# A change to a kernel

A Trainium2 kernel in raw Bass. Each change is traced through the code before it is run; then its result is given, and at the end why.

## The inputs

From the reference program:

~~~python
kernel_name = 'mk_conv_seq_d2_conv_nhwc768_r2_0c302d'
_drawn_inputs = setup_inputs
def setup_inputs(seed: int=0):
    np.random.seed(seed)
    _w = jnp.asarray
    def _rec_inputs():
        import jax
        import jax.numpy as jnp
        _gk = jax.random.key(seed)
        x = -2.692e-05 + 0.9999 * jax.random.normal(jax.random.fold_in(_gk, 1), (4, 45, 90, 384), jnp.float32)
        return x
    x = _rec_inputs()
    def _L0_conv_setup():
        import jax, jax.numpy as jnp
        import numpy as np
        NUM_BLOCKS = 8
        BLOCK = 48
        FACTOR = 1
        LAM = 0.01
        FRAC = 1.0
        SCALE = 0.02
        def _softshrink(v, lam):
            return jnp.where(v > lam, v - lam, jnp.where(v < -lam, v + lam, 0.0))
        key = jax.random.key(seed)
        k1, k2, k3, k4, k5 = jax.random.split(key, 5)
        B, H, W, C = (4, 45, 90, 384)
        x = jax.random.normal(k1, (B, H, W, C), jnp.float32)
        w1 = SCALE * jax.random.normal(k2, (2, NUM_BLOCKS, BLOCK, BLOCK * FACTOR), jnp.float32)
        b1 = SCALE * jax.random.normal(k3, (2, NUM_BLOCKS, BLOCK * FACTOR), jnp.float32)
        w2 = SCALE * jax.random.normal(k4, (2, NUM_BLOCKS, BLOCK * FACTOR, BLOCK), jnp.float32)
        b2 = SCALE * jax.random.normal(k5, (2, NUM_BLOCKS, BLOCK), jnp.float32)
        return {'x': x, 'w1': w1, 'b1': b1, 'w2': w2, 'b2': b2}
    _L0_conv_all = _L0_conv_setup()
    _L0_conv_in = {k: v for k, v in _L0_conv_all.items() if k in ('w1', 'b1', 'w2', 'b2')}
    del _L0_conv_all
    def _L1_conv_setup():
        import jax, jax.numpy as jnp
        import numpy as np
        NUM_BLOCKS = 8
        SPARSITY = 0.01
        HARD_FRAC = 1.0
        HSF = 1
        SCALE = 0.02
        def _softshrink(v, lam):
            return jnp.sign(v) * jnp.maximum(jnp.abs(v) - lam, 0.0)
        key = jax.random.key(seed)
        ks = jax.random.split(key, 5)
        B, H, W, C = (4, 45, 90, 384)
        nb, bs = (NUM_BLOCKS, C // NUM_BLOCKS)
        x = jax.random.normal(ks[0], (B, H, W, C), jnp.float32)
        w1 = SCALE * jax.random.normal(ks[1], (2, nb, bs, bs * HSF), jnp.float32)
        b1 = SCALE * jax.random.normal(ks[2], (2, nb, bs * HSF), jnp.float32)
        w2 = SCALE * jax.random.normal(ks[3], (2, nb, bs * HSF, bs), jnp.float32)
        b2 = SCALE * jax.random.normal(ks[4], (2, nb, bs), jnp.float32)
        return {'x': x, 'w1': w1, 'b1': b1, 'w2': w2, 'b2': b2}
    _L1_conv_all = _L1_conv_setup()
    _L1_conv_in = {k: v for k, v in _L1_conv_all.items() if k in ('w1', 'b1', 'w2', 'b2')}
    del _L1_conv_all
    return {'x': x, 'L0_conv_w1': _L0_conv_in['w1'], 'L0_conv_b1': _L0_conv_in['b1'], 'L0_conv_w2': _L0_conv_in['w2'], 'L0_conv_b2': _L0_conv_in['b2'], 'L1_conv_w1': _L1_conv_in['w1'], 'L1_conv_b1': _L1_conv_in['b1'], 'L1_conv_w2': _L1_conv_in['w2'], 'L1_conv_b2': _L1_conv_in['b2']}
def setup_inputs(seed=0):
    import zlib
    import numpy as np
    out = dict(_drawn_inputs(seed))
    spreads = {}
    factors = {'L0_conv_w1': 8.0,
     'L0_conv_b1': 8.0,
     'L0_conv_w2': 8.0,
     'L0_conv_b2': 8.0,
     'L1_conv_w1': 4.64,
     'L1_conv_b1': 8.0,
     'L1_conv_w2': 3.845,
     'L1_conv_b2': 3.753}
    for name, (base, spread) in spreads.items():
        noise = np.random.default_rng([zlib.crc32(name.encode()), seed]).standard_normal(out[name].shape)
        drawn = base * np.exp(spread * noise) if base else spread * noise
        out[name] = jnp.asarray(drawn.astype(out[name].dtype))
    for name, factor in factors.items():
        out[name] = (out[name] * factor).astype(out[name].dtype)
    return out
~~~

## The kernel

This version passes the check below. Parts that the changes do not touch are left out, as marked.

~~~python
from contextlib import ExitStack
import numpy as np
import concourse.bass as bass
from concourse import mybir
F32 = mybir.dt.float32
F32R = mybir.dt.float32r
ALU = mybir.AluOpType
ACT = mybir.ActivationFunctionType
B, H, W, C = 4, 45, 90, 384
KW = (H // 2 + 1)
KWP = KW + 1
BS = 48
NBLK = C // BS
LAM = 0.01
HH = H // 2 + 1
T2 = 64
PR = T2 + H
SUBS = 2
ITERS = B // SUBS
STEPK = 4
# ... lines 21 to 31 stand in the diff
    norm = 1 / np.sqrt(H * W)
    live = (kw < KW)
    parts = {}
    def put(name, rows):
        full = np.zeros((128, rows.shape[1]))
# ... lines 37 to 52 left out
    both = np.zeros((PR, 2 * H))
# ... lines 54 to 57 left out
        rows = np.stack([np.cos(aw.T) * weight[:, None], sign * np.sin(aw.T) * weight[:, None]], 1).reshape(2 * KWP, W)
        put(name, np.concatenate([rows, rows], 0))
    put("ident", np.eye(128))
    sign = np.ones((128, 1))
    sign[BS:2 * BS] = -1
    put("sign", sign)
    at, where = 0, {}
    for name, a in parts.items():
# ... lines 66 to 71 stand in the diff
        sb = lambda name, shape, dt=F32: ctx.enter_context(nc.sbuf_tensor(name, shape, dt))
        sem = lambda name: ctx.enter_context(nc.semaphore(name))
        scr_f = [nc.dram_tensor(f"scr_f{s}", (H, 2 * KWP, C), F32, kind="Internal").ap() for s in range(SUBS)]
        scr_i = [[nc.dram_tensor(f"scr_i{l}{s}", (2, 2 * KWP, (HH, H)[l], C), F32, kind="Internal").ap()
                  for s in range(SUBS)] for l in range(2)]
        img = [sb(f"img{s}", [128, H, C]) for s in range(SUBS)]
        cst = sb("cst", [128, const.shape[1]])
        K = {n: cst[:, a:a + m] for n, (a, m) in where.items()}
        iw_hi = {n: sb(f"{n}_hi", [128, W], F32R) for n in ("w_pos", "w_neg", "w_one")}
# ... lines 81 to 96 stand in the diff
        img_clr = [sem(f"img{s}_cleared") for s in range(SUBS)]
        ps_clr, wfix = sem("psum_cleared"), sem("weights_cleared")
# ... lines 99 to 105 stand in the diff
                                               "b_act", "b_dve", "c_act", "c_dve", "d_clip", "d_ss", "t_act", "t_dve",
# ... lines 107 to 131 stand in the diff
            return [2 * j, 2 * j + 1][: H - 2 * j]
        def dve_copy(dst, src):
            return nc.vector.tensor_copy(dst, src)
        def dve_relu(dst, src):
            return nc.vector.tensor_scalar(dst, src, 0.0, None, ALU.max)
        def dve_mid(dve, l, s, it):
            m, nb = mid[l], (2, 4)[l]
            def d_ss(n):
                for q in range(nb):
                    dve.wait_ge(m["d_clip"], n * nb + q + 1)
# ... lines 142 to 149 left out
            def e_lo(n):
                for q in range(nb):
                    dve.wait_ge(m["e_hi"], n * nb + q + 1)
                    rows = (T2 + 2 * HH, 2 * H)[l]
                    nc.vector.tensor_tensor(et[0:rows, q % 2, 1, :], ps[0:rows, 4 + q, 0:C],
                                            et[0:rows, q % 2, 0, :].bitcast(F32), ALU.subtract).then_inc(m["e_lo"], 1)
            def first(i):
                n = mid_count(it, s, i)
                for q in range(1, nb, 2):
                    a_copy(dve, dve_copy, l, n, q, "a_dve")
                for q in range(1, nb, 2):
                    b_copy(dve, dve_copy, l, n, q, "b_dve")
                for q in range(1, nb, 2):
                    c_relu(dve, dve_relu, l, n, q, "c_dve")
            def rest(i):
                n = mid_count(it, s, i)
                d_ss(n)
# ... lines 167 to 173 stand in the diff
                d_ss(o)
                for q in range(1, nb, 2):
                    b_copy(dve, dve_copy, l, n, q, "b_dve")
                for q in range(1, nb, 2):
                    t_copy(dve, dve_copy, l, o, q, "t_dve")
                for q in range(1, nb, 2):
# ... lines 180 to 194 stand in the diff
                nc.vector.tensor_copy(dst, src).then_inc(fw_dve, 1)
        def a_copy(eng, copy, l, n, q, done):
            nb = (2, 4)[l]
            eng.wait_ge(mid[l]["a_mm"], n * nb + q + 1)
            if l == 0:
                dst, src = z[0:PR, q, 0:C], ps[0:PR, q, 0:C]
            else:
                dst = z[0:PR, q // 2, :].rearrange("p (b r c) -> p b r c", r=2, c=BS)[:, :, q % 2, :]
                src = ps[0:PR, q, 0:C].rearrange("p (b c) -> p b c", c=BS)
            copy(dst, src).then_inc(mid[l][done], 1)
        def b_copy(eng, copy, l, n, q, done):
            nb = (2, 4)[l]
            eng.wait_ge(mid[l]["b_mm"], n * nb + q + 1)
            pair, b0, bank = (q, 0, 2 + q) if l == 0 else (q // 2, 4 * (q % 2), q)
            dst = xt[0:2 * BS, b0:b0 + 4, pair * 2 * H:(pair + 1) * 2 * H].rearrange("p b (k m) -> p b k m", k=2)
            src = ps[0:2 * BS, bank, :].rearrange("p (b k m) -> p b k m", b=4, k=2)[:, :, :, 0:H]
            copy(dst, src).then_inc(mid[l][done], 1)
        def c_relu(eng, relu, l, n, q, done):
            nb = (2, 4)[l]
            eng.wait_ge(mid[l]["c_mm"], n * nb + q + 1)
            dst = o1[0:2 * BS, 2 * q:2 * q + 2, :].rearrange("p b n -> p (b n)")
            relu(dst, ps[0:2 * BS, q, 0:2 * NM]).then_inc(mid[l][done], 1)
        def t_copy(eng, copy, l, n, q, done):
            nb = (2, 4)[l]
            eng.wait_ge(mid[l]["t_mm"], n * nb + q + 1)
            if l == 0:
                dst, src = spec[0:PR, q, :], ps[0:PR, 6 + q, 0:C]
            else:
                dst = spec[0:PR, q, :].rearrange("p (b c) -> p b c", c=BS)
                src = ps[0:PR, 4 + q, :].rearrange("p (b c) -> p b c", c=T2)[:, :, 0:BS]
            copy(dst, src).then_inc(mid[l][done], 1)
        def act_copy(dst, src):
# ... lines 227 to 329 stand in the diff
            clears += [(grow[T2:128, :, :], 0.0), (jring[2 * BS:128, :, :].bitcast(F32), 0.0), (ss[:, :, :, :], 0.0),
                       (xt[2 * BS:2 * BS + 1, :, :], 1.0), (o1[2 * BS:2 * BS + 1, :, :], 1.0)]
            for n, (t, v) in enumerate(clears):
                nc.gpsimd.memset(t, v).then_inc(wfix, 1)
                pool.wait_ge(wfix, n + 1)
# ... lines 335 to 364 stand in the diff
            act.wait_ge(wfix, 4)
            n = 2 * BS
            for t, a, b in ((w1[0], l0_w1, l0_b1), (w2[0], l0_w2, l0_b2)):
                for j in range(2):
# ... lines 369 to 371 left out
            for t, a, b in ((w1[1], l1_w1, l1_b1), (w2[1], l1_w2, l1_b2)):
                for i in range(2):
                    for o in range(2):
                        act.dma_start(t[i * BS:(i + 1) * BS, :, o * BS:(o + 1) * BS],
                                      a[i ^ o].rearrange("n i o -> i n o")).then_inc(w_ld, 16)
                for o in range(2):
# ... lines 378 to 390 stand in the diff
            for k in range(NXC):
                nc.vector.memset(img[0][T2:128, k * XCH:(k + 1) * XCH, :], 0.0).then_inc(img_clr[0], 1)
            dve.wait_ge(c_ld, 16)
            for n in iw_hi:
                nc.vector.tensor_copy(iw_hi[n][:, :], K[n]).then_inc(w_ok, 1)
            dve.wait_ge(w_ld, 16 * 18)
            dve.wait_ge(w_ok, 3)
            for n in iw_hi:
                nc.vector.tensor_tensor(iw_lo[n][:, :], K[n], iw_hi[n][:, :].bitcast(F32), ALU.subtract).then_inc(w_ok, 1)
            for t in (w1[1], w2[1]):
                v = t[0:2 * BS, :, 0:BS]
                nc.vector.tensor_scalar(v, v, K["sign"][0:2 * BS, :], None, ALU.mult).then_inc(w_ok, 1)
            for t in w2:
# ... lines 404 to 421 stand in the diff
                                y, p = img[s][0:W, hs[0]:hs[1] + 1:hs[1] - hs[0], :], ps[0:W, bank:bank + 2, 0:C]
                            nc.vector.tensor_tensor(y, p, y, ALU.add).then_inc(iw_add, 1)
        @block.tensor
        def _(pe):
            mm = nc.tensor.matmul
# ... lines 427 to 475 stand in the diff
                            last = mm(ps[t * T2:t * T2 + H, q, 0:C], K[name], grow[:, 2 * pair + t, :], start=True, stop=True)
                        last.then_inc(m["a_mm"], 1)
                def b_transpose(n):
                    for q in range(nb):
                        pair, b0, bank = (q, 0, 2 + q) if l == 0 else (q // 2, 4 * (q % 2), q)
                        if l == 0:
                            pe.wait_ge(m[("a_act", "a_dve")[q]], n + 1)
                        elif q % 2 == 0:
                            pe.wait_ge(m["a_act"], n * 2 + pair + 1)
# ... lines 485 to 488 left out
                        last.then_inc(m["b_mm"], 1)
                def c_block(n):
                    pe.wait_ge(m["b_act"], (n + 1) * half)
                    pe.wait_ge(m["b_dve"], (n + 1) * half)
                    for q in range(nb):
# ... lines 494 to 503 stand in the diff
                                last = mm(ps[0:2 * BS, 4 + q, r * NM:(r + 1) * NM], w2[0][:, 2 * q + r, :], o1[:, 2 * q + r, :], start=True, stop=True)
                            else:
                                for t in range(2):
                                    last = mm(ps[t * T2:t * T2 + BS, 4 + q, r * NM:(r + 1) * NM],
                                              w2[1][:, 2 * q + t, r * BS:(r + 1) * BS], o1[:, 2 * q + t, :], start=True, stop=True)
                        last.then_inc(m["d_mm"], 1)
                def t_transpose(n):
                    pe.wait_ge(m["d_ss"], (n + 1) * nb)
                    for q in range(nb):
                        rows, wide, bank = (2 * BS, 2 * BS, 6 + q) if l == 0 else (T2 + BS, 128, 4 + q)
                        for b in range(4):
                            modes = ss[0:rows, b, 2 * q:2 * q + 2, :].rearrange("p k m -> p (k m)")[:, 0:PR]
                            last = nc.tensor.transpose(ps[0:PR, bank, b * wide:b * wide + rows], modes, K["ident"][0:rows, 0:rows])
                        last.then_inc(m["t_mm"], 1)
                def e_h(n):
                    for q in range(nb):
                        eng = ("t_act", "t_dve")[q % 2]
                        pe.wait_ge(m[eng], n * half + q // 2 + 1)
                        if l == 0:
                            for t in range(2):
                                last = mm(ps[t * T2:t * T2 + 2 * HH, 4 + q, 0:C], K[("u0_lo", "u0_hi")[t]][0:PR, :],
                                          spec[0:PR, q, :], start=True, stop=True)
# ... lines 526 to 570 stand in the diff
    from concourse.bass_utils import run_bass_kernel_spmd
    nc = bacc.Bacc("TRN2", target_bir_lowering=False, num_devices=1)
    const, where = constants()
    arrays, args = {}, []
# ... lines 575 to 578 left out
    for name, a in arrays.items():
        args.append(nc.dram_tensor(name, a.shape, mybir.dt.from_np(a.dtype), kind="ExternalInput").ap())
# ... lines 581 to 584 left out
~~~

## The check

Each version is built for the chip and then run in the instruction-level simulator with its race detector on. The run must end, and the outputs must be finite and agree with the reference within bounds. A version can fail by a data race, a semaphore race, a deadlock, NaN or inf, wrong values, a read of memory that it has not written, or a refusal by the build. The simulator fills memory that was never written with NaN and refuses most reads of bytes that still belong to an earlier tile.

## Change 1, to the kernel above

~~~diff
--- before.py
+++ after.py
@@ -21,11 +21,10 @@
 STEPS = KWP // STEPK
 NM = STEPK * H
 HP = (H + 1) // 2
-FCH = 3
+FCH = 2
 NFC = -(-HP // FCH)
 XCH = 9
 NXC = H // XCH
-NCONST = {}
 def constants():
     w, kw = np.arange(W), np.arange(KWP)
     h, kh = np.arange(H), np.arange(H)
@@ -66,6 +65,67 @@
         where[name] = (at, a.shape[1])
         at += a.shape[1]
     return np.concatenate(list(parts.values()), 1).astype(np.float32), where
+class Ring:
+    def __init__(self, slots, uses):
+        self.uses, self.total, self.count = uses, [0] * slots, {}
+        for phase, (n, adds) in uses.items():
+            for c, add in enumerate(adds):
+                self.total[c % n] += add
+                self.count[phase, c] = self.total[c % n]
+    def slot(self, phase, c):
+        return c % self.uses[phase][0]
+    def landed(self, it, phase, c):
+        return it * self.total[self.slot(phase, c)] + self.count[phase, c]
+    def vacant(self, it, phase, c):
+        before = self.count[phase, c] - self.uses[phase][1][c]
+        return it * self.total[self.slot(phase, c)] + before if before else None
+    def ended(self, it, phase):
+        n, adds = self.uses[phase]
+        last = {c % n: c for c in range(len(adds))}
+        return [(k, self.landed(it, phase, c)) for k, c in last.items()]
+def schedule():
+    order = []
+    def groups(kind, l, s):
+        n = 4 if kind == "fwd" else 2
+        return [(kind, l, s, tuple(range(j, min(j + n, HP)))) for j in range(0, HP, n)]
+    def plain(gs):
+        for g in gs:
+            half[0] ^= 1
+            order.append(g + (half[0],))
+    half = [1]
+    def middle(l, s, light, start, late=(), g0=None, j0=None):
+        light = list(light)
+        def gap(i, h):
+            if i >= start and light:
+                order.append(light.pop(0) + (h,))
+        for i in range(STEPS):
+            order.append(("a", l, s, i))
+            if i == 0 and j0:
+                order.append(("j0",) + j0)
+            gap(i, 1)
+            order.append(("b", l, s, i))
+            if i:
+                order.append(("d", l, s, i - 1))
+            order.append(("c", l, s, i))
+            if i:
+                order.append(("t", l, s, i - 1))
+            gap(i, 0)
+            if i:
+                order.append(("e", l, s, i - 1))
+        half[0] = 0
+        plain(light + list(late))
+        if g0:
+            order.append(("g0",) + g0)
+        order.extend((k, l, s, STEPS - 1) for k in "dte")
+    plain(groups("fwd", 0, 0))
+    order.append(("g0", 0, 0))
+    middle(0, 0, groups("fwd", 0, 1), 0, g0=(0, 1))
+    middle(0, 1, groups("inv", 0, 0), 1, groups("fwd", 1, 0), g0=(1, 0), j0=(0, 0))
+    middle(1, 0, groups("inv", 0, 1), 1, groups("fwd", 1, 1), g0=(1, 1), j0=(0, 1))
+    middle(1, 1, groups("inv", 1, 0), 1, j0=(1, 0))
+    order.append(("j0", 1, 1))
+    plain(groups("inv", 1, 1))
+    return order
 def spectral_layers(nc, x, l0_w1, l0_b1, l0_w2, l0_b2, l1_w1, l1_b1, l1_w2, l1_b2, const, out, where):
     ctx = ExitStack()
     with ctx:
@@ -81,16 +141,19 @@
         iw_lo = {n: sb(f"{n}_lo", [128, W], F32R) for n in ("w_pos", "w_neg", "w_one")}
         w1 = [sb("w1_0", [2 * BS + 1, NBLK // 2, 2 * BS]), sb("w1_1", [2 * BS + 1, NBLK, 2 * BS])]
         w2 = [sb("w2_0", [2 * BS + 1, NBLK // 2, 2 * BS]), sb("w2_1", [2 * BS + 1, NBLK, 2 * BS])]
-        jring = sb("jring", [128, 6, C], F32R)
-        grow = sb("grow", [128, STEPK, C])
-        z = sb("z", [128, 2, 2 * C])
+        fring = sb("fring", [128, 2, FCH, C])
+        jring = sb("jring", [128, 2, 2, C], F32R)
+        with nc.sbuf_tensor("grow", [128, STEPK, C], F32) as grow, nc.sbuf_tensor("z", [128, 2, 2 * C], F32) as z:
+            pass
+        jmore = sb("jmore", [128, 4, 2, C], F32R)
+        zf = z[:, :, :].rearrange("p k (j c) -> p k j c", c=C)
+        fslots = [fring[:, 0], fring[:, 1], zf[:, 0], zf[:, 1]]
+        jslots = [jring[:, 0], jring[:, 1]] + [jmore[:, k] for k in range(4)]
         xt = sb("xt", [2 * BS + 1, NBLK, NM])
         o1 = sb("o1", [2 * BS + 1, NBLK, NM])
+        clip = sb("clip", [112, 2, 2 * NM])
         ss = sb("ss", [112, 4, STEPK * 2, T2])
-        late = sb("late", [128, 4 * 2 * NM + STEPK * C])
-        fring = late[:, 0:2 * FCH * C].rearrange("p (k j c) -> p k j c", k=2, j=FCH)
-        clip = late[:, 0:4 * 2 * NM].rearrange("p (q n) -> p q n", q=4)
-        spec = late[:, 4 * 2 * NM:].rearrange("p (k c) -> p k c", k=STEPK)
+        spec = sb("spec", [128, STEPK, C])
         et = sb("et", [128, 2, 2, C], F32R)
         ps = ctx.enter_context(nc.psum_tensor("ps", [128, 8, 512], F32))
         c_ld, w_ld, w_ok = sem("const_loaded"), sem("weights_loaded"), sem("weights_ready")
@@ -99,7 +162,7 @@
         x_ld = [[sem(f"x{s}_{k}_loaded") for k in range(NXC)] for s in range(SUBS)]
         y_st = [[sem(f"y{s}_{k}_stored") for k in range(NXC)] for s in range(SUBS)]
         fw_mm, fw_act, fw_dve = sem("fw_product"), sem("fw_copied_act"), sem("fw_copied_dve")
-        f_st = [sem(f"f_slot{k}_stored") for k in range(2)]
+        f_st = [sem(f"f_slot{k}_stored") for k in range(4)]
         mid = []
         for l in range(2):
             m = {n: sem(f"l{l}_{n}") for n in ("a_mm", "b_mm", "c_mm", "d_mm", "t_mm", "e_mm", "a_act", "a_dve",
@@ -107,25 +170,19 @@
                                                "e_hi", "e_lo", "g_ld")}
             m["e_st"] = [sem(f"l{l}_e_slot{k}_stored") for k in range(2)]
             mid.append(m)
-        j_ld = [[sem(f"j{l}_slot{k}_loaded") for k in range((2, 3)[l])] for l in range(2)]
+        j_ld = [sem(f"j_slot{k}_loaded") for k in range(6)]
         iw_mm, iw_add = sem("iw_product"), sem("iw_added")
-        JS, JH, JC = (2, 3), (3, 2), (-(-HH // 3), -(-H // 2))
-        uses = lambda l, k: len(range(k, JC[l], JS[l]))
-        jobs_of = lambda l, c: (min(3 * c + 3, HP) if l == 0 else c + 1)
-        def phases():
-            for l in range(2):
-                for kind in ("fwd", "mid", "inv"):
-                    for s in range(SUBS):
-                        yield kind, l, s
+        f_adds = [32] * (NFC - 1) + [16]
+        f_ring = Ring(4, {(0, 0): (4, f_adds), (0, 1): (2, f_adds), (1, 0): (4, f_adds), (1, 1): (4, f_adds)})
+        JC = (-(-HH // 2), HP)
+        j_ring = Ring(6, {(0, 0): (2, [16] * JC[0]), (0, 1): (2, [16] * JC[0]),
+                          (1, 0): (2, [16] * JC[1]), (1, 1): (6, [16] * JC[1])})
+        jobs_of = lambda l, c: min(2 * c + 2, HP) if l == 0 else c + 1
+        order = schedule()
         def fw_count(it, l, s):
             return (it * 2 + l) * SUBS + s
         def mid_count(it, s, i):
             return (it * SUBS + s) * STEPS + i
-        def skewed(eng, first, rest, both):
-            first(0)
-            with eng.Fori(1, STEPS) as i:
-                both(i)
-            rest(STEPS - 1)
         def inv_rows(l, j):
             if l == 0:
                 return [j, H - j] if j else [0]
@@ -167,7 +224,7 @@
                 for q in range(1, nb, 2):
                     t_copy(dve, dve_copy, l, n, q, "t_dve")
                 e_lo(n)
-            def both(i):
+            def both(i, second):
                 n, o = mid_count(it, s, i), mid_count(it, s, i - 1)
                 for q in range(1, nb, 2):
                     a_copy(dve, dve_copy, l, n, q, "a_dve")
@@ -180,15 +237,13 @@
                     c_relu(dve, dve_relu, l, n, q, "c_dve")
                 e_lo(o)
             skewed(dve, first, rest, both)
-        def copy_fwd(eng, j, ph):
-            c = j // FCH
+        def copy_fwd(eng, it, l, s, j, half):
+            ph, c = fw_count(it, l, s), j // FCH
             rows = T2 + 2 * KWP if 2 * j + 1 < H else 2 * KWP
-            if c >= 2:
-                eng.wait_ge(f_st[c % 2], 32 * (ph * (NFC // 2) + c // 2))
-            else:
-                eng.wait_ge(f_st[c % 2], 32 * (ph * (NFC // 2)))
+            if f_ring.vacant(it, (l, s), c) is not None:
+                eng.wait_ge(f_st[f_ring.slot((l, s), c)], f_ring.vacant(it, (l, s), c))
             eng.wait_ge(fw_mm, ph * HP + j + 1)
-            dst, src = fring[0:rows, c % 2, j % FCH, :], ps[0:rows, j % 8, 0:C]
+            dst, src = fslots[f_ring.slot((l, s), c)][0:rows, j % FCH, :], ps[0:rows, 4 * half + j % 4, 0:C]
             if j % 2 == 0:
                 nc.scalar.activation(dst, src, ACT.Copy).then_inc(fw_act, 1)
             else:
@@ -227,103 +282,79 @@
             return nc.scalar.activation(dst, src, ACT.Copy)
         def act_relu(dst, src):
             return nc.scalar.activation(dst, src, ACT.Relu)
-        def act_mid(act, l, s, it):
-            m, nb = mid[l], (2, 4)[l]
-            ph_b = fw_count(it, l, SUBS - 1)
-            def d_clip(n):
-                for k in range(2):
-                    act.wait_ge(f_st[k], (ph_b + 1) * 32 * NFC // 2)
-                for q in range(nb):
-                    act.wait_ge(m["d_mm"], n * nb + q + 1)
-                    rows = (2 * BS, T2 + BS)[l]
-                    act_relu(clip[0:rows, q, :], ps[0:rows, 4 + q, 0:2 * NM]).then_inc(m["d_clip"], 1)
-            def e_hi(n):
-                for q in range(nb):
-                    act.wait_ge(m["e_mm"], n * nb + q + 1)
-                    if l == 0:
-                        act.wait_ge(m["e_st"][q % 2], 32 * n)
-                    else:
-                        act.wait_ge(m["e_st"][q % 2], 32 * n + 16 * (q // 2))
-                    rows = (T2 + 2 * HH, 2 * H)[l]
-                    act_copy(et[0:rows, q % 2, 0, :], ps[0:rows, 4 + q, 0:C]).then_inc(m["e_hi"], 1)
-            def first(i):
-                n = mid_count(it, s, i)
-                for q in range(0, nb, 2):
-                    a_copy(act, act_copy, l, n, q, "a_act")
-                for q in range(0, nb, 2):
-                    b_copy(act, act_copy, l, n, q, "b_act")
-                for q in range(0, nb, 2):
-                    c_relu(act, act_relu, l, n, q, "c_act")
-            def rest(i):
-                n = mid_count(it, s, i)
-                d_clip(n)
-                for q in range(0, nb, 2):
-                    t_copy(act, act_copy, l, n, q, "t_act")
-                e_hi(n)
-            def both(i):
-                n, o = mid_count(it, s, i), mid_count(it, s, i - 1)
-                for q in range(0, nb, 2):
-                    a_copy(act, act_copy, l, n, q, "a_act")
-                d_clip(o)
-                for q in range(0, nb, 2):
-                    b_copy(act, act_copy, l, n, q, "b_act")
-                for q in range(0, nb, 2):
-                    t_copy(act, act_copy, l, o, q, "t_act")
-                for q in range(0, nb, 2):
-                    c_relu(act, act_relu, l, n, q, "c_act")
-                e_hi(o)
-            skewed(act, first, rest, both)
+        def stage_copies(eng, kind, copy, relu, l, n, parity):
+            name = "act" if parity == 0 else "dve"
+            for q in range(parity, (2, 4)[l], 2):
+                if kind == "a":
+                    a_copy(eng, copy, l, n, q, "a_" + name)
+                elif kind == "b":
+                    b_copy(eng, copy, l, n, q, "b_" + name)
+                elif kind == "c":
+                    c_relu(eng, relu, l, n, q, "c_" + name)
+                elif kind == "t":
+                    t_copy(eng, copy, l, n, q, "t_" + name)
         block = ctx.enter_context(nc.Block())
         @block.sync
         def _(sp):
-            def load_x(b, s, k):
-                sp.dma_start(img[s][0:W, k * XCH:(k + 1) * XCH, :],
-                             x[b, k * XCH:(k + 1) * XCH].rearrange("h w c -> w h c")).then_inc(x_ld[s][k], 16)
-            for s in range(SUBS):
-                for k in range(NXC):
-                    sp.wait_ge(img_clr[s], k + 1)
-                    load_x(s, s, k)
+            def load_g(it, l, s, i):
+                rows = scr_f[s].rearrange("h (e k) c -> (h e) k c", e=2)
+                sp.dma_start(grow[0:2 * H, :, :], rows[:, i * STEPK:(i + 1) * STEPK, :]).then_inc(mid[l]["g_ld"], 16)
+            def load_j(it, l, s, c):
+                rows = scr_i[l][s].rearrange("e q h c -> (e q) h c")
+                h0, h1 = 2 * c, min(2 * c + 2, (HH, H)[l])
+                k = j_ring.slot((l, s), c)
+                sp.dma_start(jslots[k][0:4 * KWP, 0:h1 - h0, :].bitcast(F32), rows[:, h0:h1, :]).then_inc(j_ld[k], 16)
             for it in range(ITERS):
-                for kind, l, s in phases():
+                for kind, l, s, *what in order:
+                    m, nb, ph = mid[l], (2, 4)[l], fw_count(it, l, s)
+                    if kind == "g0":
+                        for k, n in f_ring.ended(it, (l, s)):
+                            sp.wait_ge(f_st[k], n)
+                        if (l, s) == (0, 1):
+                            sp.wait_ge(m["a_mm"], (mid_count(it, 0, 0) + STEPS) * nb)
+                        load_g(it, l, s, 0)
+                    if kind == "a" and what[0] + 1 < STEPS:
+                        sp.wait_ge(m["a_mm"], (mid_count(it, s, what[0]) + 1) * nb)
+                        load_g(it, l, s, what[0] + 1)
+                    if kind == "e":
+                        i = what[0]
+                        for q in range(nb):
+                            sp.wait_ge(m["e_lo"], mid_count(it, s, i) * nb + q + 1)
+                            if l == 0:
+                                for t in range(2):
+                                    kk = STEPK * i + 2 * q + t
+                                    dst = scr_i[0][s][:, 2 * kk:2 * kk + 2].rearrange("e u h c -> (u h) e c")
+                                    sp.dma_start(dst, et[t * T2:t * T2 + 2 * HH, q % 2, :, :].bitcast(F32)).then_inc(m["e_st"][q % 2], 16)
+                            else:
+                                kk = STEPK * i + q
+                                dst = scr_i[1][s][:, 2 * kk:2 * kk + 2].rearrange("e u h c -> (u h) e c")
+                                sp.dma_start(dst, et[0:2 * H, q % 2, :, :].bitcast(F32)).then_inc(m["e_st"][q % 2], 16)
                     if kind == "fwd":
-                        ph = fw_count(it, l, s)
-                        for c in range(NFC):
+                        jobs = what[0]
+                        for c in range(jobs[0] // FCH, jobs[-1] // FCH + 1):
                             j0, j1 = c * FCH, min((c + 1) * FCH, HP)
                             sp.wait_ge(fw_act, ph * 12 + (j1 + 1) // 2)
-                            sp.wait_ge(fw_dve, ph * 11 + j1 // 2)
+                            if j1 - j0 == FCH:
+                                sp.wait_ge(fw_dve, ph * 11 + j1 // 2)
+                            k = f_ring.slot((l, s), c)
                             for t in range(2):
                                 n = len(range(2 * j0 + t, min(2 * j1, H), 2))
-                                dst = scr_f[s][2 * j0 + t:2 * j0 + t + 2 * n - 1:2].rearrange("h q c -> q h c")
-                                sp.dma_start(dst, fring[t * T2:t * T2 + 2 * KWP, c % 2, 0:n, :]).then_inc(f_st[c % 2], 16)
-                    if kind == "mid":
-                        m = mid[l]
-                        for i in range(STEPS):
-                            n = (it * SUBS + s) * STEPS + i
-                            nb = (2, 4)[l]
-                            for q in range(nb):
-                                sp.wait_ge(m["e_lo"], n * nb + q + 1)
-                                if l == 0:
-                                    for t in range(2):
-                                        kk = STEPK * i + 2 * q + t
-                                        dst = scr_i[0][s][:, 2 * kk:2 * kk + 2].rearrange("e u h c -> (u h) e c")
-                                        sp.dma_start(dst, et[t * T2:t * T2 + 2 * HH, q % 2, :, :].bitcast(F32)).then_inc(m["e_st"][q % 2], 16)
-                                else:
-                                    kk = STEPK * i + q
-                                    dst = scr_i[1][s][:, 2 * kk:2 * kk + 2].rearrange("e u h c -> (u h) e c")
-                                    sp.dma_start(dst, et[0:2 * H, q % 2, :, :].bitcast(F32)).then_inc(m["e_st"][q % 2], 16)
-                    if kind == "inv" and l == 1:
-                        ph = fw_count(it, l, s)
-                        for k in range(NXC + 1):
-                            if k < NXC:
-                                sp.wait_ge(iw_add, ph * HP + min(-(-(k + 1) * XCH // 2), HP))
-                                sp.dma_start(out[it * SUBS + s, k * XCH:(k + 1) * XCH].rearrange("h w c -> w h c"),
-                                             img[s][0:W, k * XCH:(k + 1) * XCH, :]).then_inc(y_st[s][k], 16)
-                            if k > 0 and it + 1 < ITERS:
-                                sp.wait_ge(y_st[s][k - 1], 16 * (it + 1))
-                                load_x((it + 1) * SUBS + s, s, k - 1)
-            for s in range(SUBS):
-                for k in range(NXC):
-                    sp.wait_ge(y_st[s][k], 16 * ITERS)
+                                if n:
+                                    dst = scr_f[s][2 * j0 + t:2 * j0 + t + 2 * n - 1:2].rearrange("h q c -> q h c")
+                                    sp.dma_start(dst, fslots[k][t * T2:t * T2 + 2 * KWP, 0:n, :]).then_inc(f_st[k], 16)
+                    if kind == "j0":
+                        for k in range(2):
+                            sp.wait_ge(m["e_st"][k], (mid_count(it, s, 0) + STEPS) * 32)
+                        if (l, s) != (0, 0):
+                            sp.wait_ge(iw_mm, ph * HP)
+                        for c in range(j_ring.uses[l, s][0]):
+                            load_j(it, l, s, c)
+                    if kind == "inv":
+                        R, jobs = j_ring.uses[l, s][0], what[0]
+                        for c in range(R, JC[l]):
+                            if jobs[0] < jobs_of(l, c - R) <= jobs[-1] + 1:
+                                sp.wait_ge(iw_mm, ph * HP + jobs_of(l, c - R))
+                                load_j(it, l, s, c)
         @block.gpsimd
         def _(pool):
             clears = [(t[:, :, :], 0.0) for t in (w1[0], w1[1], w2[0], w2[1])]
@@ -335,30 +366,27 @@
             for k in range(NXC):
                 nc.gpsimd.memset(img[1][T2:128, k * XCH:(k + 1) * XCH, :], 0.0).then_inc(img_clr[1], 1)
                 pool.wait_ge(img_clr[1], k + 1)
+            def load_x(b, s, k):
+                pool.dma_start(img[s][0:W, k * XCH:(k + 1) * XCH, :],
+                               x[b, k * XCH:(k + 1) * XCH].rearrange("h w c -> w h c")).then_inc(x_ld[s][k], 16)
+            for s in range(SUBS):
+                for k in range(NXC):
+                    pool.wait_ge(img_clr[s], k + 1)
+                    load_x(s, s, k)
             for it in range(ITERS):
-                for kind, l, s in phases():
-                    ph = fw_count(it, l, s)
-                    if kind == "mid":
-                        m, nb = mid[l], (2, 4)[l]
-                        for k in range(2):
-                            pool.wait_ge(f_st[k], (ph + 1) * 32 * NFC // 2)
-                        rows = scr_f[s].rearrange("h (e k) c -> (h e) k c", e=2)
-                        for i in range(STEPS):
-                            pool.wait_ge(m["a_mm"], mid_count(it, s, i) * nb)
-                            pool.dma_start(grow[0:2 * H, :, :], rows[:, i * STEPK:(i + 1) * STEPK, :]).then_inc(m["g_ld"], 16)
-                    if kind == "inv":
-                        for k in range(2):
-                            pool.wait_ge(mid[l]["e_st"][k], (mid_count(it, s, 0) + STEPS) * (32, 32)[l])
-                        rows = scr_i[l][s].rearrange("e q h c -> (e q) h c")
-                        for c in range(JC[l]):
-                            h0, h1 = c * JH[l], min((c + 1) * JH[l], (HH, H)[l])
-                            if c < JS[l]:
-                                pool.wait_ge(iw_mm, ph * HP)
-                            else:
-                                pool.wait_ge(iw_mm, ph * HP + jobs_of(l, c - JS[l]))
-                            k = c % JS[l]
-                            pool.dma_start(jring[0:4 * KWP, k * JH[l]:k * JH[l] + h1 - h0, :].bitcast(F32),
-                                           rows[:, h0:h1, :]).then_inc(j_ld[l][k], 16)
+                for s in range(SUBS):
+                    ph = fw_count(it, 1, s)
+                    for k in range(NXC + 1):
+                        if k < NXC:
+                            pool.wait_ge(iw_add, ph * HP + min(-(-(k + 1) * XCH // 2), HP))
+                            pool.dma_start(out[it * SUBS + s, k * XCH:(k + 1) * XCH].rearrange("h w c -> w h c"),
+                                           img[s][0:W, k * XCH:(k + 1) * XCH, :]).then_inc(y_st[s][k], 16)
+                        if k > 0 and it + 1 < ITERS:
+                            pool.wait_ge(y_st[s][k - 1], 16 * (it + 1))
+                            load_x((it + 1) * SUBS + s, s, k - 1)
+            for s in range(SUBS):
+                for k in range(NXC):
+                    pool.wait_ge(y_st[s][k], 16 * ITERS)
         @block.scalar
         def _(act):
             act.dma_start(cst[:, :], const).then_inc(c_ld, 16)
@@ -378,13 +406,27 @@
                     act.dma_start(t[n:n + 1, :, o * BS:(o + 1) * BS], b[o:o + 1]).then_inc(w_ld, 16)
             act.wait_ge(ps_clr, 1)
             with act.Fori(0, ITERS) as it:
-                for kind, l, s in phases():
-                    ph = fw_count(it, l, s)
+                for kind, l, s, *what in order:
+                    m, nb = mid[l], (2, 4)[l]
                     if kind == "fwd":
-                        for j in range(0, HP, 2):
-                            copy_fwd(act, j, ph)
-                    if kind == "mid":
-                        act_mid(act, l, s, it)
+                        for j in what[0][::2]:
+                            copy_fwd(act, it, l, s, j, what[1])
+                    if kind in ("a", "b", "c", "t"):
+                        stage_copies(act, kind, act_copy, act_relu, l, mid_count(it, s, what[0]), 0)
+                    if kind == "d":
+                        n, rows = mid_count(it, s, what[0]), (2 * BS, T2 + BS)[l]
+                        for q in range(nb):
+                            if q >= 2:
+                                act.wait_ge(m["d_ss"], n * nb + q - 1)
+                            act.wait_ge(m["d_mm"], n * nb + q + 1)
+                            act_relu(clip[0:rows, q % 2, :], ps[0:rows, 4 + q, 0:2 * NM]).then_inc(m["d_clip"], 1)
+                    if kind == "e":
+                        n, rows = mid_count(it, s, what[0]), (T2 + 2 * HH, 2 * H)[l]
+                        for q in range(nb):
+                            act.wait_ge(m["e_mm"], n * nb + q + 1)
+                            if (s, what[0]) != (0, 0) or q >= 2:
+                                act.wait_ge(m["e_st"][q % 2], 32 * n + 16 * (q // 2))
+                            act_copy(et[0:rows, q % 2, 0, :], ps[0:rows, 4 + q, 0:C]).then_inc(m["e_hi"], 1)
         @block.vector
         def _(dve):
             nc.vector.memset(ps[:, :, :], 0.0).then_inc(ps_clr, 1)
@@ -404,18 +446,35 @@
                 v = t[2 * BS:2 * BS + 1, :, :]
                 nc.vector.tensor_scalar(v, v, LAM, None, ALU.add).then_inc(w_ok, 1)
             with dve.Fori(0, ITERS) as it:
-                for kind, l, s in phases():
-                    ph = fw_count(it, l, s)
+                for kind, l, s, *what in order:
+                    m, nb, ph = mid[l], (2, 4)[l], fw_count(it, l, s)
                     if kind == "fwd":
-                        for j in range(1, HP, 2):
-                            copy_fwd(dve, j, ph)
-                    if kind == "mid":
-                        dve_mid(dve, l, s, it)
+                        for j in what[0][1::2]:
+                            copy_fwd(dve, it, l, s, j, what[1])
+                    if kind in ("a", "b", "c", "t"):
+                        stage_copies(dve, kind, dve_copy, dve_relu, l, mid_count(it, s, what[0]), 1)
+                    if kind == "d":
+                        n, rows = mid_count(it, s, what[0]), (2 * BS, T2 + BS)[l]
+                        for q in range(nb):
+                            dve.wait_ge(m["d_clip"], n * nb + q + 1)
+                            for r in range(2):
+                                part = slice(r * NM, (r + 1) * NM)
+                                dst = ss[0:rows, 2 * q + r, 0:STEPK, 0:H] if l == 0 else ss[0:rows, q, r:2 * STEPK:2, 0:H]
+                                last = nc.vector.scalar_tensor_tensor(
+                                    out=dst, in0=clip[0:rows, q % 2, part].rearrange("p (k m) -> p k m", m=H), scalar=2 * LAM,
+                                    in1=ps[0:rows, 4 + q, part].rearrange("p (k m) -> p k m", m=H), op0=ALU.min, op1=ALU.subtract)
+                            last.then_inc(m["d_ss"], 1)
+                    if kind == "e":
+                        n, rows = mid_count(it, s, what[0]), (T2 + 2 * HH, 2 * H)[l]
+                        for q in range(nb):
+                            dve.wait_ge(m["e_hi"], n * nb + q + 1)
+                            nc.vector.tensor_tensor(et[0:rows, q % 2, 1, :], ps[0:rows, 4 + q, 0:C],
+                                                    et[0:rows, q % 2, 0, :].bitcast(F32), ALU.subtract).then_inc(m["e_lo"], 1)
                     if kind == "inv":
-                        for j in range(HP):
+                        for j in what[0]:
                             dve.wait_ge(iw_mm, ph * HP + j + 1)
                             hs = inv_rows(l, j)
-                            bank = 2 * (j % 4)
+                            bank = 4 * what[1] + 2 * (j % 2)
                             if len(hs) == 1:
                                 y, p = img[s][0:W, hs[0], :], ps[0:W, bank, 0:C]
                             else:
@@ -427,49 +486,48 @@
             pe.wait_ge(c_ld, 16)
             pe.wait_ge(ps_clr, 1)
             pe.wait_ge(wfix, 9)
-            def fwd(l, s, it):
+            tenant = [None, None]
+            def vacate(half):
+                for sem_, n in tenant[half] or []:
+                    pe.wait_ge(sem_, n)
+            def fwd(l, s, it, jobs, half):
                 ph = fw_count(it, l, s)
-                for j in range(HP):
+                vacate(half)
+                for j in jobs:
                     for k in range(NXC):
                         if l == 0 and 2 * j <= k * XCH < 2 * j + 2:
                             pe.wait_ge(x_ld[s][k], 16 * (it + 1))
-                    if j >= 8:
-                        if j % 2 == 0:
-                            pe.wait_ge(fw_act, ph * 12 + (j - 8) // 2 + 1)
-                        else:
-                            pe.wait_ge(fw_dve, ph * 11 + (j - 8) // 2 + 1)
+                    if l == 1 and j == 0:
+                        pe.wait_ge(iw_add, (ph - 1) * HP)
                     for t in range(2):
                         h = 2 * j + t
                         if h < H:
-                            last = mm(ps[t * T2:t * T2 + 2 * KWP, j % 8, 0:C], K["w_fwd"], img[s][:, h, :], start=True, stop=True)
+                            last = mm(ps[t * T2:t * T2 + 2 * KWP, 4 * half + j % 4, 0:C], K["w_fwd"], img[s][:, h, :], start=True, stop=True)
                     last.then_inc(fw_mm, 1)
-            def inv(l, s, it):
+                tenant[half] = [(fw_act, ph * 12 + jobs[-1] // 2 + 1)]
+                if len(jobs) > 1:
+                    tenant[half].append((fw_dve, ph * 11 + (jobs[-1] + 1) // 2))
+            def inv(l, s, it, jobs, half):
                 ph = fw_count(it, l, s)
-                if (l, s) == (0, 0):
-                    pe.wait_ge(w_ok, 10)
-                for j in range(HP):
-                    c, at = (j // 3, j % 3) if l == 0 else (j, 0)
-                    k = c % JS[l]
+                vacate(half)
+                for j in jobs:
+                    c, at = (j // 2, j % 2) if l == 0 else (j, 0)
+                    k = j_ring.slot((l, s), c)
                     if at == 0:
-                        before = it * SUBS + s
-                        pe.wait_ge(j_ld[l][k], 16 * (before * uses(l, k) + c // JS[l] + 1))
-                    if j >= 4:
-                        pe.wait_ge(iw_add, ph * HP + j - 3)
-                    elif s == 1:
-                        pe.wait_ge(iw_add, ph * HP + min(j - 2, 0))
+                        pe.wait_ge(j_ld[k], j_ring.landed(it, (l, s), c))
                     for t, _h in enumerate(inv_rows(l, j)):
                         n = ("w_pos", "w_neg")[t] if l == 0 else "w_one"
-                        row = jring[:, k * JH[l] + (at if l == 0 else t), :]
-                        mm(ps[0:W, 2 * (j % 4) + t, 0:C], iw_hi[n][:, :], row, start=True, stop=False)
-                        last = mm(ps[0:W, 2 * (j % 4) + t, 0:C], iw_lo[n][:, :], row, start=False, stop=True)
+                        bank, row = 4 * half + 2 * (j % 2) + t, jslots[k][:, at if l == 0 else t, :]
+                        mm(ps[0:W, bank, 0:C], iw_hi[n][:, :], row, start=True, stop=False)
+                        last = mm(ps[0:W, bank, 0:C], iw_lo[n][:, :], row, start=False, stop=True)
                     last.then_inc(iw_mm, 1)
-            def middle(l, s, it):
+                tenant[half] = [(iw_add, ph * HP + jobs[-1] + 1)]
+            def stage(kind, l, s, it, i):
                 m, nb = mid[l], (2, 4)[l]
                 half = nb // 2
                 def a_h(n):
                     pe.wait_ge(m["g_ld"], 16 * (n + 1))
-                    pe.wait_ge(m["c_act"], n * half)
-                    pe.wait_ge(m["c_dve"], n * half)
+                    vacate(0)
                     for q in range(nb):
                         pair, name = (q, "h_cas") if l == 0 else (q // 2, ("h_re", "h_im")[q % 2])
                         for t in range(2):
@@ -494,10 +552,11 @@
                         for b in range(2):
                             last = mm(ps[0:2 * BS, q, b * NM:(b + 1) * NM], w1[l][:, 2 * q + b, :], xt[:, 2 * q + b, :], start=True, stop=True)
                         last.then_inc(m["c_mm"], 1)
+                    tenant[0] = [(m["c_act"], (n + 1) * half), (m["c_dve"], (n + 1) * half)]
                 def d_block(n):
                     pe.wait_ge(m["c_act"], (n + 1) * half)
                     pe.wait_ge(m["c_dve"], (n + 1) * half)
-                    pe.wait_ge(m["e_lo"], n * nb)
+                    vacate(1)
                     for q in range(nb):
                         for r in range(2):
                             if l == 0:
@@ -526,45 +585,19 @@
                         else:
                             last = mm(ps[0:2 * H, 4 + q, 0:C], K["u1"][0:PR, :], spec[0:PR, q, :], start=True, stop=True)
                         last.then_inc(m["e_mm"], 1)
-                def first(i):
-                    n = mid_count(it, s, i)
-                    a_h(n)
-                    b_transpose(n)
-                    c_block(n)
-                def rest(i):
-                    n = mid_count(it, s, i)
-                    d_block(n)
-                    t_transpose(n)
-                    e_h(n)
-                def both(i):
-                    n, o = mid_count(it, s, i), mid_count(it, s, i - 1)
-                    a_h(n)
-                    d_block(o)
-                    b_transpose(n)
-                    t_transpose(o)
-                    c_block(n)
-                    e_h(o)
-                skewed(pe, first, rest, both)
+                    tenant[1] = [(m["e_lo"], (n + 1) * nb)]
+                {"a": a_h, "b": b_transpose, "c": c_block, "d": d_block, "t": t_transpose, "e": e_h}[kind](mid_count(it, s, i))
             with pe.Fori(0, ITERS) as it:
-                for kind, l, s in phases():
-                    ph = fw_count(it, l, s)
+                for n, (kind, l, s, *what) in enumerate(order):
                     if kind == "fwd":
-                        pe.wait_ge(iw_add, (it * 2 + l) * SUBS * HP)
-                        if s == 1:
-                            pe.wait_ge(fw_act, ph * 12)
-                            pe.wait_ge(fw_dve, ph * 11)
-                        fwd(l, s, it)
-                    if kind == "mid":
-                        if s == 0:
-                            pe.wait_ge(fw_act, (ph + 2) * 12)
-                            pe.wait_ge(fw_dve, (ph + 2) * 11)
-                        if l == 0 and s == 0:
+                        fwd(l, s, it, *what)
+                    elif kind == "inv":
+                        inv(l, s, it, *what)
+                    elif kind in "abcdte":
+                        if kind == "c" and l == 0 and s == 0 and what[0] == 0:
                             pe.wait_ge(w_ok, 10)
-                        middle(l, s, it)
-                    if kind == "inv":
-                        if s == 0:
-                            pe.wait_ge(mid[l]["e_lo"], (it * SUBS + SUBS) * STEPS * (2, 4)[l])
-                        inv(l, s, it)
+                        stage(kind, l, s, it, *what)
+                pe.wait_ge(iw_add, (fw_count(it, 1, 1) + 1) * HP)
     return nc
 def kernel(**inputs):
     import concourse.bacc as bacc
~~~

### Trace

1. The hunks, in order.
- Constants: `FCH` 3→2, so `NFC` is 12 (HP=23). `NCONST` goes.
- New `Ring` (semaphore counts per slot) and `schedule()` (one static order for SP, ACT, DVE and PE).
- Buffers: `fring`, `jring` [128,2,2,C], `grow` and `z` opened in a `with` that closes at once, then `jmore` [128,4,2,C]. `fslots` and `jslots` are views. `clip` gets two slots, `spec` its own tensor, and `late` goes.
- Semaphores: four `f_st`, six `j_ld`, `f_ring`, `j_ring`.
- `copy_fwd`: bank `4*half + j%4`, slot from the ring.
- ACT, DVE, SP: stages dispatched from `order`. SP takes the `grow` and `jslots` loads.
- Pool: image loads and output stores. The clears list is unchanged.
- PE: `tenant`/`vacate` for bank halves, and a final `iw_add` wait.

2. Space, in bytes per partition. `img` 2·69120=138240; `iw_hi`+`iw_lo` 2160; weights 9216; `fring` 6144; `jring` 6144; `jmore` 12288; `clip` 2880; `spec` 6144; `xt`+`o1` 11520; `ss` 8192; `et` 6144. The sum is 209072, before `cst`. The old layout had 33408 where the new one has 33600, so growth is 192. The `cst` widths are partly omitted; by the row shapes they are near 764 columns, or 3056 bytes. The total is then about 212128 against the usable space of about 208 KiB that the Trainium skill's SBUF page gives. No overflow is shown.

3. Overlay. `grow` is 4·384·4=6144 bytes, `z` is 2·768·4=6144, and `jmore` is 12288. Both handles are released before `jmore` is opened, so `jmore` is meant to cover them: `jslots[2..3]` lie on `grow`, `jslots[4..5]` on `z`. `grow` and `z` remain in use through their old names. `zf[:, 0]` holds 2·384 columns, exactly one FCH=2 chunk.

4. Is `z` still read when a forward slot overwrites it? (0,1) uses only two slots, since `middle(0,0)` is live. (1,0) uses four, but its groups are the `late` ones, after the last `b` of `middle(0,1)` in PE order. `eng.wait_ge(fw_mm, ph * HP + j + 1)` puts each copy behind those transposes. `middle(1,0)` cannot overwrite `z` early, because `g0` waits on every `f_ring.ended` value before loading `grow`. This closes.

5. Ring counts. Adds are 32 for chunks 0..10 and 16 for chunk 11 (only j=22, h=44). With four slots, slot 3 takes chunks 3, 7 and 11, or 80; with two, slot 1 takes 5·32+16=176. SP issues one DMA for the last chunk because of `if n:`. The additions agree, and `vacant` gives the value just before its own chunk, or None for the first chunk of each slot in (0,0).

6. Bank halves. Groups of `fwd` hold four jobs, one per bank. `inv` groups hold two jobs of two banks each: `4*half + 2*(j%2)` gives 0,2 or 4,6, with t adding one. Stages a, b, c use banks 0–3; d, t, e use 4–7. `gap(i,1)` puts light work in half 1 before `d`, which calls `vacate(1)`; `gap(i,0)` follows `c`, whose tenant is replaced, and the next `a` calls `vacate(0)`. This closes for engine reads against PE writes.

7. `grow` reload. `sp.wait_ge(m["a_mm"], (mid_count(it, s, what[0]) + 1) * nb)` precedes load i+1. For (0,1) the explicit `a_mm` wait covers the last step of (0,0). For (1,0), the forward chunks finish only after the previous `a` in PE order. Loads do not overtake readers.

8. Could the order deadlock? SP's `inv` refill waits for `iw_mm` up to `jobs_of(l, c - R)` inside the current group only, and its `e` entry waits for work that comes earlier on PE, ACT and DVE. For l=0, R=2: group (0,1) consumes chunk 0 and then loads chunk 2, needed two groups later. For (1,1), R=6 and six chunks are preloaded by `j0`. `vacate` waits refer to earlier groups. No cycle is found.

9. `clip` with two slots: for q≥2 ACT waits `m["d_ss"]` at `n * nb + q - 1`, the completion of q-2. Across steps, PE's `t` waits all `d_ss`, then ACT's `t_copy` waits for `t_mm`, which orders the next `d`. This closes.

10. New reads of `jmore`. In `inv`, `row = jslots[k][:, at if l == 0 else t, :]` takes all 128 partitions, against `iw_hi[n][:, :]`, also 128. Who writes those bytes? `load_j` writes `jslots[k][0:4 * KWP, ...]`, with KWP=24: rows 0–95. Rows 96–127 need a clear. For `jring` it is `(jring[2 * BS:128, :, :].bitcast(F32), 0.0)`, 2·BS=96. That partial index still covers the four-dimensional tensor.

11. Is there such a clear for `jmore`? The list holds four weight tensors, then `grow[T2:128]`, `jring[96:128]`, `ss`, and the one-rows of `xt` and `o1`: nine, matching `pe.wait_ge(wfix, 9)`. Neither `jmore` nor `z` is named. Nothing else writes under the name `jmore` except `load_j`.

12. Could the tails be covered through the old names? For `jslots[2..3]`, rows 64–127 were zeroed as `grow`, so the bits of rows 96–127 are zero, but they were written as `grow` and never as `jmore`. The check refuses most reads of bytes that still belong to an earlier tile.
For `jslots[4..5]`, `z` is written by `a_copy` at rows 0:PR, PR=64+45=109, and by `copy_fwd` at rows 0:64+48=112. Rows 112–127 are written by nobody, under any name. Zero rows in the weights do not help, since zero times NaN is NaN.

13. Are these slots reached? `j_ring` gives (1,1) six slots. `j0` for (1,1) loads chunks 0..5, and job j=2 reads `jslots[2]`, j=4 reads `jslots[4]`, both in iteration 0. Phases (0,0), (0,1) and (1,0) use slots 0 and 1 only, so all earlier work is unaffected. The fault is met on every schedule.
If the allocator did not place `jmore` over the released bytes, rows 96–127 of `jmore` would be unwritten altogether, with the same end.

14. Reuse in the other direction. In iteration 1, `grow` is reloaded at rows 0–89 only, so rows 90–95 keep `jmore` bytes, read by `grow[:, 2 * pair + t, :]`. That is later than step 13. The reuse itself is ordered: SP's `g0` waits follow the forward copies, and these wait for `fw_mm` of matmuls that PE issues after its last `jmore` reads.

15. Weighing. Ordering, counts and banks close; space is tight but not shown to overflow. The certain fault is the 128-partition read of `jslots[2..5]` in the last inverse phase, where only rows 0–95 belong to `jmore` and rows 112–127 over `z` were never written. The forecast is a read of memory still owned by an earlier tensor or never written. The never-written bytes would give NaN if the simulator let the read through, which is the second-ranked way of failing.

Verdict before the run: it reads memory that it has not written, or goes out of bounds (chance of passing: 4 in 100).

### Result

The version read memory that it had not written, or went out of bounds.

~~~text
RuntimeError: Attempt to read data for sbuf tensor jmore (id: 23) accessed memory that's potentially conflicting with
  - grow (line 146, 
~~~

## Trying a fix

Steps 10 to 13 found it: the refused `jmore` read is the full-height `row`, meeting `grow` below row 96; the message is cut after `grow (line 146,`. Step 14 names the twin: rows 90 to 95 of `grow`. Both products must read only loaded rows, 96 and 90.

~~~diff
--- before.py
+++ after.py
@@ -518,7 +518,7 @@
                     for t, _h in enumerate(inv_rows(l, j)):
                         n = ("w_pos", "w_neg")[t] if l == 0 else "w_one"
-                        bank, row = 4 * half + 2 * (j % 2) + t, jslots[k][:, at if l == 0 else t, :]
-                        mm(ps[0:W, bank, 0:C], iw_hi[n][:, :], row, start=True, stop=False)
-                        last = mm(ps[0:W, bank, 0:C], iw_lo[n][:, :], row, start=False, stop=True)
+                        bank, row = 4 * half + 2 * (j % 2) + t, jslots[k][0:4 * KWP, at if l == 0 else t, :]
+                        mm(ps[0:W, bank, 0:C], iw_hi[n][0:4 * KWP, :], row, start=True, stop=False)
+                        last = mm(ps[0:W, bank, 0:C], iw_lo[n][0:4 * KWP, :], row, start=False, stop=True)
                     last.then_inc(iw_mm, 1)
                 tenant[half] = [(iw_add, ph * HP + jobs[-1] + 1)]
@@ -532,5 +532,5 @@
                         pair, name = (q, "h_cas") if l == 0 else (q // 2, ("h_re", "h_im")[q % 2])
                         for t in range(2):
-                            last = mm(ps[t * T2:t * T2 + H, q, 0:C], K[name], grow[:, 2 * pair + t, :], start=True, stop=True)
+                            last = mm(ps[t * T2:t * T2 + H, q, 0:C], K[name][0:2 * H, :], grow[0:2 * H, 2 * pair + t, :], start=True, stop=True)
                         last.then_inc(m["a_mm"], 1)
                 def b_transpose(n):
~~~

Every remaining row of both products is rewritten by its own load, `load_j` or `load_g`, so the ownership stays right in both iterations. The dropped rows were zeros in the working kernel, so sums keep their value. No count or space changes. The risks are a 96-row F32R product, which has no printed precedent, and a race or semaphore fault in the new schedule that the early stop hid, above all at the turn into iteration 1. Chance of passing: 77 in 100.

The patched version passed the check.

The run confirms that narrowing both products, 96 rows through `jslots` and 90 of `grow`, lets the kernel pass; the patched version was not run on a chip. The 96-row F32R product built and gave right values. The patch cures the fault and gives up no overlap and no part of the change. The `grow` hunk was not tested alone, so its need rests on step 14. The `z` reads in left-out lines could not be checked.

## Why change 1 failed

The rule comes from the message and the check: most reads under one tensor's name are refused where the bytes still belong to another tensor placed there, this matmul's among them. Before the change every slot of the inverse phases lay in `jring`, and the clear of `jring[2 * BS:128, ...]` wrote its padding rows under the right name. `grow` then shared its bytes with no other tensor, so its own clear lasted.

Harm on a chip is unclear. The padding rows of the two slots over `grow` hold zeros there. Those over `z` have rows 112–127 that no printed line writes; they meet weight rows that `np.zeros((128, ...))` appears to leave zero, so only a leftover NaN or inf would spoil the product. In iteration 1, rows 90 to 95 of `grow` hold values left through `jmore`; the lines that fill the `h_` constants are left out, so it is not shown whether zero weights would cancel them.

The trace in hindsight. Steps 10 to 13 decided it, with step 14 for the second place; these hold. Recounted and right: 209072 bytes without `cst`, growth 192, 9 clears, ring sums 80 and 176. The `cst` width in step 2 rested on left-out lines, as did the `z` reads in step 4.

The message settles the doubt in step 13 over placement: `jmore` does conflict with `grow`. The fault of step 14 was never reached, since the failing run stopped earlier. The patched version lacks it: the product takes `grow[0:2 * H, ...]`, which each `load_g` rewrites in full, so it needs no clear and no added wait.

To carry over. When ring slots move into a tensor laid over released ones, compare the partitions loaded with those the matmul reads. Either limit the product to the loaded rows, or check that the padding rows are cleared under the new name after the old tensors' last use, and again for the old name when a loop returns to it.
